# A change to a kernel

A Trainium2 kernel in raw Bass. Each change is traced through the code before it is run; then its result is given, and at the end why.

## The inputs

From the reference program:

~~~python
kernel_name = 'mk_seq_preln_d4_jaxref_r8_82fd76'
~~~

The reference program's inputs, by name, type and shape:

~~~text
L0_attn_x: float32 [2, 1024, 256]
L0_attn_Wq: float32 [256, 256]
L0_attn_bq: float32 [256]
L0_attn_Wk: float32 [256, 256]
L0_attn_bk: float32 [256]
L0_attn_Wv: float32 [256, 256]
L0_attn_bv: float32 [256]
L0_attn_Wo: float32 [256, 256]
L0_attn_bo: float32 [256]
L0_ffn_in_gamma: float32 [256]
L0_ffn_in_beta: float32 [256]
L0_ffn_agg_w: float32 [256, 256]
L0_ffn_agg_b: float32 [256]
L0_ffn_pn_gamma: float32 [256]
L0_ffn_pn_beta: float32 [256]
L0_ffn_d1_w: float32 [256, 1024]
L0_ffn_d1_b: float32 [1024]
L0_ffn_d2_w: float32 [1024, 256]
L0_ffn_d2_b: float32 [256]
L0_ffn_bc_w: float32 [256, 256]
L0_ffn_bc_b: float32 [256]
L0_ffn_gate_w: float32 [256, 256]
L0_ffn_gate_b: float32 [256]
L0_ffn_out_gamma: float32 [256]
L0_ffn_out_beta: float32 [256]
L1_attn_Wq: bfloat16 [4, 256, 256]
L1_attn_bq: bfloat16 [4, 256]
L1_attn_Wk: bfloat16 [4, 256, 256]
L1_attn_bk: bfloat16 [4, 256]
L1_attn_Wv: bfloat16 [4, 256, 256]
L1_attn_bv: bfloat16 [4, 256]
L1_attn_Wo: bfloat16 [4, 256, 256]
L1_attn_bo: bfloat16 [4, 256]
L1_ffn_w_norm: float32 [256]
L1_ffn_w_router: float32 [256, 32]
L1_ffn_w_gate: float32 [32, 256, 176]
L1_ffn_w_up: float32 [32, 256, 176]
L1_ffn_w_down: float32 [32, 176, 256]
L1_ffn_sw_gate: float32 [256, 704]
L1_ffn_sw_up: float32 [256, 704]
L1_ffn_sw_down: float32 [704, 256]
L1_ffn_w_shared_gate: float32 [256, 1]
L2_attn_ln_w: float32 [256]
L2_attn_ln_b: float32 [256]
L2_attn_in_proj_w: float32 [1288, 256]
L2_attn_dt_bias: float32 [8]
L2_attn_A_log: float32 [8]
L2_attn_Dp: float32 [8]
L2_attn_norm_w: float32 [512]
L2_attn_out_proj_w: float32 [256, 512]
L2_attn_fc1_w: float32 [1024, 256]
L2_attn_fc1_b: float32 [1024]
L2_attn_fc2_w: float32 [256, 1024]
L2_attn_fc2_b: float32 [256]
L2_ffn_gate_w: float32 [8, 256]
L2_ffn_expert_gate: float32 [8, 176, 256]
L2_ffn_expert_up: float32 [8, 176, 256]
L2_ffn_expert_down: float32 [8, 256, 176]
L2_ffn_shared_gate: float32 [352, 256]
L2_ffn_shared_up: float32 [352, 256]
L2_ffn_shared_down: float32 [256, 352]
L3_attn_w_qkvz: float32 [8192, 256]
L3_attn_w_ba: float32 [64, 256]
L3_attn_conv_w: float32 [6144, 1, 4]
L3_attn_A_log: float32 [32]
L3_attn_dt_bias: float32 [32]
L3_attn_norm_weight: float32 [64]
L3_attn_w_out: float32 [256, 2048]
L3_ffn_w_gate_up: float32 [2048, 256]
L3_ffn_w_proj: float32 [256, 1024]
~~~

## The kernel

This version passes the check below. Parts that the changes do not touch are left out, as marked.

~~~python
import numpy as np
from contextlib import ExitStack
import concourse.bass as bass
from concourse import mybir
FIRST_STAGE, LAST_STAGE = 0, 7
F32 = mybir.dt.float32
BF16 = mybir.dt.bfloat16
I32 = mybir.dt.int32
U32 = mybir.dt.uint32
ALU = mybir.AluOpType
ACT = mybir.ActivationFunctionType
AX = mybir.AxisListType
P = 128
B, S, H = 2, 1024, 256
T = B * S
NT = T // P
KC = H // P
BANK = 512
# ... lines 19 to 24 left out
        self.hT = sb("h_normT", [P, KC, T])
# ... lines 26 to 28 left out
        self.ps = es.enter_context(nc.psum_tensor("ps", [P, 8, BANK], F32))
# ... lines 30 to 84 left out
        h_ready, turned, copied = ph.sem("h"), ph.sem("turned"), ph.sem("copied")
# ... lines 86 to 124 left out
def attention0(core):
    nc, ps, hT, dram = core.nc, core.ps, core.hT, core.dram
    with Phase(core, "a0") as ph:
# ... lines 128 to 130 left out
        wo = ph.sb("wo", [P, HF0, PA0, H])
# ... lines 132 to 156 left out
        NPF = len(pairs) // HF0
# ... lines 158 to 160 left out
        NVW = NT // 2
        beside = {5 * n + 4: n for n in range(NPF + NVW)}
# ... lines 163 to 203 left out
            def project(n):
                f, i, c = pairs[n]
                bank = 2 * (n % 4) if f == 0 else 6
                if f == 0 and n >= 4:
                    pe.wait_ge(rotd, 2 * (n - 4) + 2)
                if f == 1:
                    pe.wait_ge(rotd, 2 * n)
                pe.wait_ge(wload1 if f else wload0, 16)
                for s in range(2):
                    for k in range(KC):
                        last = pe.matmul(ps[:, bank + s, :], wqk[:, f, k, 2 * c + s, :], hT[:, k, i * BANK:(i + 1) * BANK],
                                         start=(k == 0), stop=(k == KC - 1))
                last.then_inc(proj, 1)
# ... lines 217 to 285 left out
            def values(n):
                w, kt = rounds[n]
                f, b, qb, p = windows[w]
                c0 = first_col(w, kt)
                if kt == 0 and w >= 2:
                    pe.wait_ge(o_norm, w - 1)
                for s in range(4):
                    if s % 2 == 0:
                        pe.wait_ge(probs, 2 * n + s // 2 + 1)
                    head = 8 * f + 2 * s + p
                    last = pe.matmul(ps[strips(s), 6 + w % 2, c0:BANK], v[:, b * NQ + kt, head * VS:head * VS + VW],
                                     prob[:, (2 * n + s // 2) % 3, s % 2, c0:BANK], start=(kt == 0), stop=(kt == last_kt(w)),
                                     tile_position=(0, VW * s))
                    if s % 2:
                        last.then_inc(pv_done, 1)
# ... lines 301 to 370 left out
            def values(n):
                dve.wait_ge(vproj, n + 1)
                if n == 0:
                    dve.wait_ge(const2, 16 * 4)
                d = v[:, 2 * n:2 * n + 2, 0:NH0 * VS].rearrange("p t (h d) -> p t h d", d=VS)[:, :, :, 0:D0]
                for j in range(2):
                    last = dve.tensor_tensor(d[:, j], ps[:, 6 + n % 2, j * H:(j + 1) * H].rearrange("p (h d) -> p h d", d=D0),
                                             bv[:].rearrange("p (h d) -> p h d", d=D0), ALU.add)
                last.then_inc(v_done, 1)
# ... lines 380 to 411 left out
    wo = np.zeros((P, HF0, PA0, H), np.float32)
# ... lines 413 to 415 left out
        rows = slice(f * P, (f + 1) * P)
# ... lines 417 to 447 left out
def thought0(core):
    nc, ps, hT, dram = core.nc, core.ps, core.hT, core.dram
    with Phase(core, "f0") as ph:
# ... lines 451 to 469 left out
        HALF = NT // B
# ... lines 471 to 565 left out
        def _(dve):
# ... lines 567 to 616 left out
            def finish(b):
                tiles = range(b * HALF, (b + 1) * HALF)
# ... lines 619 to 667 left out
    nc, ps, hT, dram = core.nc, core.ps, core.hT, core.dram
# ... lines 669 to 870 left out
    ps, hT = core.ps, core.hT
    for b, tb in enumerate(blocks):
# ... lines 873 to 897 left out
def route1(core, rows_in, wv, gidx, sgu, sd, sgate, wgu, wd):
    nc, ps, hT, dram, x1 = core.nc, core.ps, core.hT, core.dram, core.h
    with Phase(core, "r1") as ph:
        wn, wr = ph.sb("wn", [P, H]), ph.sb("wr", [P, KC, E1 + 1])
        before, base = ph.sb("before", [P, P]), ph.sb("base", [P, E1])
# ... lines 903 to 923 left out
        HALF = NT // 2
# ... lines 925 to 1004 left out
        def _(dve):
# ... lines 1006 to 1047 left out
            rows = base[:].unsqueeze(1).broadcast_to([P, NT, E1])
# ... lines 1049 to 1079 left out
def expert_rows1(core, rows_in, rows_out, wgu, wd):
    nc, ps, dram = core.nc, core.ps, core.dram
    with Phase(core, "e1") as ph:
# ... lines 1083 to 1087 left out
        turned, xT_ready, gu, silu_ready, hid_ready, down, y_ready = (
            ph.sem(n) for n in ("turned", "xT", "gu", "silu", "hid", "down", "y"))
# ... lines 1090 to 1167 left out
    nc, ps = core.nc, core.ps
# ... lines 1169 to 1243 left out
def affine_norm2(core):
    nc, ps, dram, h = core.nc, core.ps, core.dram, core.h
    with Phase(core, "n2") as ph:
# ... lines 1247 to 1249 left out
        load, stat, aggr, std_ready, own_dve, x_h, centred, scaled, h_ready, turned, copied = (
# ... lines 1251 to 1302 left out
    nc, ps, hT, dram = core.nc, core.ps, core.hT, core.dram
# ... lines 1304 to 1312 left out
        upto, after = ph.sb("upto", [P, P]), ph.sb("after", [P, P])
# ... lines 1314 to 1574 left out
    nc, ps, hT, dram = core.nc, core.ps, core.hT, core.dram
# ... lines 1576 to 1649 left out
def experts2(core):
    nc, ps, hT, dram = core.nc, core.ps, core.hT, core.dram
    NTB = T // BANK
    with Phase(core, "e2") as ph:
# ... lines 1654 to 1660 left out
        rest, part = ph.sb("rest", [P, NT, E2]), ph.sb("part", [P, NT, E2], BF16)
        wT = ph.sb("wT", [P, T], BF16)
        silu, hid = ph.sb("silu", [P, 2, BANK]), ph.sb("hid", [P, 2, RC2, BANK])
        (load_r, load, const, logit, ex_in, ex_r, own_dve, w_r, turned, wT_r, gu, silu_r, wsp, hid_r, down, x_added) = (
            ph.sem(n) for n in ("load_r", "load", "const", "logit", "ex_in", "ex", "own_dve", "w", "turned", "wT", "gu", "silu", "wsp",
                                "hid", "down", "x"))
# ... lines 1667 to 1808 left out
NH3, DK3, CH3 = 32, 64, 64
PAIRS3 = NH3 // 2
TAPS3 = 4
NC3 = S // CH3
HALF = CH3
# ... lines 1814 to 1832 left out
def gates3(core, ct, beta, gl, eg, egr, gcs):
    nc, ps, hT, dram = core.nc, core.ps, core.hT, core.dram
    with Phase(core, "b3") as ph:
# ... lines 1836 to 1843 left out
        part = lambda n: ps[:, 0:B, 0:NC3 * 2 * PAIRS3].rearrange("p b (c w i) -> p b c w i", c=NC3, w=2)[:, :, :, n, :]
# ... lines 1845 to 1852 left out
        def _(pe):
# ... lines 1854 to 1867 left out
            for i, m in enumerate((UPTO, AFTER)):
                for a in range(2):
                    for h in range(2):
                        own, to = slice(64 * h, 64 * h + 64), (h + a) % 2
# ... lines 1872 to 1907 left out
def heads3(core, ct, beta, gl, eg, egr, gcs):
    nc, ps, hT, dram = core.nc, core.ps, core.hT, core.dram
    with Phase(core, "h3") as ph:
        w, wz, wo = ph.sb("w", [P, 3, KC, P]), ph.sb("wz", [P, KC, P]), ph.sb("wo", [P, H])
# ... lines 1912 to 1915 left out
        cv = ph.sb("cv", [P, 3, S])
        zs = ph.sb("zs", [P, 2, S])
        qsq = ph.sb("qsq", [P, 2, S])
        ka = [ph.sb(f"ka{n}", [P, NC3, 2, HALF]) for n in range(2)]
        vk = core.h[:].rearrange("p t n -> p (t n)").rearrange("p (b c a n) -> p b c a n", b=2, c=NC3, a=2)
        gm, dec, xT, mT, wc, u_, pT, st = (compact(n) for n in ("gm", "dec", "xT", "mT", "wc", "u", "pT", "st"))
        y, xx = ph.sb("y", [P, NC3, DB2]), ph.sb("xx", [P, 2, NC3, DB2])
        qe = [ph.sb(f"qe{b}", [P, NC3, HALF]) for b in range(2)]
        nT, sq = compact("nT"), compact("sq")
        o = ph.sb("o", [P, S])
        ssr, sse, rec, bep, kds, sqv = (ph.sb(n, [P, NC3]) for n in ("ssr", "sse", "rec", "bep", "kds", "sqv"))
# ... lines 1927 to 1935 left out
        names = ("load", "wkload", "wqload", "wvload", "wzload", "woload", "const", "proj", "ev", "pz", "zv", "cvd", "gmd", "trk", "trv", "ksqd", "own", "ssed",
                 "sqvr", "bepd", "kdd", "kev", "vev", "seg", "decd", "dbd", "egp", "egx", "qed", "qsqd", "kk", "ntd", "atd",
                 "ncd", "nqd", "ndd", "sub", "xmd", "xdd", "nx", "yd", "y4d", "xy", "xd", "tt", "xtx", "uwp", "wd", "ud", "wk", "mtd", "ptd",
                 "sp", "sd", "loc", "op", "od", "sqod", "sqa", "msp", "lnd", "rsd", "rz", "ond", "yp", "xa")
        (load, wkload, wqload, wvload, wzload, woload, const, proj, ev, pz, zv, cv_d, gm_d, trk, trv, ksq_d, own, sse_d,
         sqv_r, bep_d, kd_d, k_ev, v_ev, seg, dec_d, db_d, eg_p, egx, qe_d, qsq_d, kk, nt_d, at_d,
         nc_d, nq_d, nd_d, sub, xm_d, xd_d, nx, y_d, y4_d, xy, x_d, tt, xtx, uw_p, w_d, u_d, wk, mt_d, pt_d,
# ... lines 1943 to 1953 stand in the diff
        grp = lambda g: slice(GC3 * g, GC3 * (g + 1))
        half = lambda g: slice(BANK * g, BANK * (g + 1))
        quarter = lambda r: slice(32 * r, 32 * r + 32)
        side = lambda r: slice(32 * (r % 2), 32 * (r % 2) + 32)
# ... lines 1958 to 1960 left out
        parted = lambda v: v.rearrange("p (j a) n -> p a j n", a=2)
        each = lambda v: v.rearrange("p (j a) -> p a j", a=2)
        turned = lambda n: ps[:, n:n + 2, :].rearrange("p a (j n) -> p a j n", n=HALF)
# ... lines 1964 to 1968 left out
        by_parity = lambda v: each(v).unsqueeze(3).broadcast_to([P, 2, GC3, HALF])
        tap = lambda pr, kind, n: cw[:, at(pr), kind, n:n + 1].rearrange("p o n -> p (o n)")
        QSCALE = DK3 * 1e-3
# ... lines 1972 to 1985 left out
        def _(sp):
            def load_w(pr, kind):
                sp.dma_start(w[:, kind], dram["d3_w"][at(pr), :, kind].rearrange("o p k n -> (o p) k n")).then_inc((wkload, wqload, wvload)[kind], 16)
            def load_wz(pr):
# ... lines 1990 to 2023 stand in the diff
            def gates(f):
                n, pr, b = f
# ... lines 2026 to 2028 left out
            def scaled(f):
                n, pr, b = f
                for g in range(2):
                    pool.wait_ge(bep_d, n + 1)
                    pool.wait_ge(dec_d, 2 * n + 2)
                    pool.tensor_tensor(dec[:, grp(g), :], dec[:, grp(g), :], per_chunk(bep[:, grp(g)]), ALU.mult).then_inc(db_d, 1)
            def solve(f):
# ... lines 2036 to 2041 left out
                for k in range(DB3 - 1):
# ... lines 2043 to 2045 left out
                    part = tmp[:, 0:below * left].rearrange("p (i c) -> p i c", c=left)
# ... lines 2047 to 2056 left out
            def gated(t):
                n, pr, b = t
                for g in range(2):
                    pool.wait_ge(o_d, 2 * n + 2)
                    pool.wait_ge(zv, 2 * n + g + 1)
# ... lines 2062 to 2069 left out
            def start(f, p):
# ... lines 2071 to 2076 left out
                scaled(f)
                solve(f)
                sided(f)
                gates(p)
# ... lines 2081 to 2089 stand in the diff
                    gates(p)
            def end(t):
                squares(t)
# ... lines 2093 to 2095 left out
        def _(pe):
            pe.wait_ge(const, 3)
            def hold(sem, value):
                pe.wait_ge(sem, value)
                pe.nop(nofuse=True)
            def pair(out, lhsT, rhs, start=True, stop=True):
# ... lines 2102 to 2121 stand in the diff
                for k in range(KC):
# ... lines 2123 to 2141 stand in the diff
                for a in range(2):
                    pe.matmul(ps[:, A3 + a, :], identb[:], flat(notyet[:]), start=True, stop=False)
                for a in range(2):
                    for h in range(2):
                        to = cross(h, a)
                        last = pe.matmul(ps[rows(to), A3 + a, :], ct[rows(h), AFTER][:, rows(h)], parted(gm[rows(h)])[:, a], start=False,
                                         stop=True, tile_position=(64 * h, 64 * to))
                last.then_inc(seg, 1)
            def decay_upto(f):
                for g in range(2):
                    pe.matmul(ps[:, A3 + g, :], ct[:, SUM], flat(gm[:, grp(g), :]), start=True, stop=True).then_inc(eg_p, 1)
            def key_products(f, g):
                for c in range(GC3 * g, GC3 * (g + 1)):
                    for h in range(2):
                        to = cross(h, c)
                        last = pe.matmul(ps[rows(to), KK[g] + c % 2, c % GC3 // 2 * P:(c % GC3 // 2 + 1) * P], cv[rows(h), 0, c * CH3:(c + 1) * CH3],
                                         cv[rows(h), 0:2, c * CH3:(c + 1) * CH3], start=True, stop=True, tile_position=(64 * h, 64 * to))
                last.then_inc(kk, 1)
            def mean_square(t):
                n = t[0]
# ... lines 2162 to 2186 stand in the diff
            def inverse_above(f):
                hold(x_d, 2 * f[0] + 2)
                hold(y4_d, 2 * f[0] + 2)
                little(ABOVEB, lambda r, c: y[quarter(r), c, :], lambda r, c: xx[quarter(r), 1, c, :], ABOVE).then_inc(tt, 1)
# ... lines 2191 to 2197 stand in the diff
                decay(f)
                hold(cv_d, 6)
                hold(dec_d, 2)
                key_products(f, 0)
                hold(k_ev, 1)
# ... lines 2203 to 2219 stand in the diff
                inverse_above(f)
            def key_side(t, u, f):
                n, pr, b = u
                def values_and_keys(g):
                    for c in range(GC3 * g, GC3 * (g + 1)):
                        last = pair(lambda r: ps[r, UW[g] + c % 2, c % GC3 // 2 * P:(c % GC3 // 2 + 1) * P],
                                    lambda r: xT[r, c, :], lambda r: vk[r, b, c, :, :])
                    last.then_inc(uw_p, 1)
                def key_sums(g):
                    hold(w_d, 2 * n + g + 1)
                    hold(u_d, 2 * n + g + 1)
                    for c in range(GC3 * g, GC3 * (g + 1)):
                        for h in range(2):
                            to = cross(h, c)
# ... lines 2234 to 2245 stand in the diff
                hold(v_ev, n + 1)
                if t:
                    hold(s_d, (NC3 - 1) * n)
# ... lines 2249 to 2261 left out
                if f:
                    pe.wait_ge(at_d, 2 * f[0] + 1)
                    decay_upto(f)
                hold(mt_d, 2 * n + 2)
                hold(pt_d, 2 * n + 2)
# ... lines 2267 to 2326 stand in the diff
                        for h in range(2):
                            own = cross(h, c)
                            last = pe.matmul(ps[rows(h), D3 + c % 2, 0:HALF], ka[b][rows(own), c, 0, :], u_[rows(own), c, :],
# ... lines 2330 to 2355 left out
                res = lambda h, c: ps[rows(1 - h), C3 + c % 2, c // 2 * HALF:(c // 2 + 1) * HALF]
                if first == 0:
                    within(0)
                for c in range(first, last):
                    if c >= 1:
                        across(c)
# ... lines 2362 to 2368 stand in the diff
            def late(t, u, f, p):
                states(t, u, f, p, CUT, NC3)
            def end(t):
                n = t[0]
                pe.wait_ge(xa, 4 * n + 4)
# ... lines 2374 to 2381 stand in the diff
            start((0, 0, 0), (1, 0, 1))
            first_step = (None, (0, 0, 0), (1, 0, 1), (2, 1, 0))
            early(*first_step)
            late(*first_step)
            early((0, 0, 0), (1, 0, 1), (2, 1, 0), (3, 1, 1))
            with pe.Fori(0, PAIRS3 - 2) as i:
# ... lines 2388 to 2399 left out
        def _(act):
            act.wait_ge(load, 32)
            def projected(p, m):
                n, pr, b = p
                kind, tb = m // 2, m % 2
                act.wait_ge(proj, 6 * n + m + 1)
                src = ps[:, PROJ[m], :]
                if m == 2 and not (isinstance(n, int) and n == 0):
                    act.wait_ge(qe_d, 2 * n)
                    act.wait_ge(qsq_d, 2 * n)
                act.activation(raw[:, kind, half(tb)], src, ACT.Copy)
                act.activation(cv[:, kind, half(tb)], src, ACT.Copy, scale=tap(pr, kind, TAPS3 - 1)).then_inc(ev, 1)
            def gate_logits(u, tb):
                n, pr, b = u
                act.wait_ge(pz, 2 * n + tb + 1)
                act.activation(zs[:, b, half(tb)], ps[:, GATE[tb], :], ACT.Sigmoid).then_inc(zv, 1)
            def key_squares(f):
                n = f[0]
                act.wait_ge(trk, n + 1)
                act.activation(flat(ksq[:]), ps[:, B3:B3 + 2, :].rearrange("p a n -> p (a n)"), ACT.Square).then_inc(ksq_d, 1)
            def root_logs(f):
                act.wait_ge(sse_d, f[0] + 1)
                act.activation(sqv[:], sse[:], ACT.Ln).then_inc(sqv_r, 1)
            def roots(f):
                n = f[0]
                act.wait_ge(sqv_r, 2 * n + 1)
                act.activation(sqv[:], sqv[:], ACT.Exp, scale=0.5).then_inc(sqv_r, 1)
            def decays(f):
                n = f[0]
                act.wait_ge(seg, n + 1)
                for a in range(2):
                    act.activation(parted(dec)[:, a], ps[:, A3 + a, :].rearrange("p (j n) -> p j n", n=HALF), ACT.Exp).then_inc(dec_d, 1)
            def decays_upto(f):
                n, pr, b = f
# ... lines 2434 to 2446 stand in the diff
                for r in range(4):
                    act.activation(y[quarter(r), :, :], nT[quarter(r), :, side(r)], ACT.Copy).then_inc(nc_d, 1)
            def logs(t):
                n = t[0]
                for g in range(2):
                    act.wait_ge(ms_p, 2 * n + g + 1)
                    act.activation(flat(rs[:, grp(g), :]), ps[:, MEAN[g], :], ACT.Ln, bias=ct[:, EPSO]).then_inc(lnd, 1)
            def norms(t):
                n = t[0]
                for g in range(2):
                    act.wait_ge(lnd, 2 * n + g + 1)
                    act.activation(flat(rs[:, grp(g), :]), flat(rs[:, grp(g), :]), ACT.Exp, scale=-0.5).then_inc(rs_d, 1)
            def inverse_pieces(f):
                n = f[0]
                act.wait_ge(nx, 2 * n + 2)
                for r in (1, 3):
                    act.activation(y[quarter(r), :, :], small(BELOWB)[quarter(r)], ACT.Copy).then_inc(y4_d, 1)
                act.wait_ge(x_d, 2 * n + 2)
                for r in range(4):
                    act.activation(xT[quarter(r), :, side(r)], xx[quarter(r), 1, :, :], ACT.Copy).then_inc(xtx, 1)
                act.preload_act_table(ACT.Exp)
                act.wait_ge(tt, n + 1)
                for r in (0, 2):
                    act.activation(xT[quarter(r), :, DB2:HALF], small(ABOVEB)[quarter(r)], ACT.Copy, scale=-1.0).then_inc(xtx, 1)
            def start(f, p):
                for m in range(6):
                    projected(f, m)
                key_squares(f)
                decays(f)
                compacted(f)
# ... lines 2477 to 2483 stand in the diff
            def step(t, u, f, p):
                n, pr, b = u
                def parts(g):
                    act.wait_ge(uw_p, 2 * n + g + 1)
                    act.activation(parted(wc[:, grp(g), :]), wide(UW[g])[:, :, :, 1, :], ACT.Copy).then_inc(w_d, 1)
                    act.activation(parted(u_[:, grp(g), :]), wide(UW[g])[:, :, :, 0, :], ACT.Copy).then_inc(u_d, 1)
# ... lines 2490 to 2497 stand in the diff
                    act.wait_ge(wk, 2 * n + g + 1)
                    act.activation(parted(mT[:, grp(g), :]), wide(UW[g])[:, :, :, 0, :], ACT.Copy).then_inc(mt_d, 1)
# ... lines 2500 to 2502 left out
                if p:
                    projected(p, 0)
                    projected(p, 1)
# ... lines 2506 to 2508 left out
                    logs(t)
                if f:
# ... lines 2511 to 2523 stand in the diff
            def outputs(t, u):
                n = u[0]
                chunks = lambda v, a: v.rearrange("p (j a n) -> p a j n", a=2, n=CH3)[:, a]
                for a in range(2):
                    act.wait_ge(o_p, NC3 * n + NC3 - 1 + a)
                    if t and a == 0:
                        act.wait_ge(y_p, 4 * t[0] + 4)
                    src = ps[:, C3 + a, :].rearrange("p (j n) -> p j n", n=CH3)
                    act.activation(chunks(o[:], a), src, ACT.Copy).then_inc(o_d, 1)
                    act.activation(chunks(sqo, a), src, ACT.Square).then_inc(sqo_d, 1)
# ... lines 2534 to 2538 left out
        def _(dve):
            LINKS = 3
            dve.wait_ge(load, 32)
            def convolve(p, e):
                n, pr, b = p
                kind, back = e // 3, e % 3 + 1
                dve.wait_ge(ev, 6 * n + 2 * kind + 2)
                if back >= 2:
                    dve.wait_ge(cv_d, 9 * n + e)
                d = cv[:, kind, back:S]
                dve.scalar_tensor_tensor(out=d, in0=raw[:, kind, 0:S - back], scalar=tap(pr, kind, TAPS3 - 1 - back), in1=d,
                                         op0=ALU.mult, op1=ALU.add).then_inc(cv_d, 1)
            def keys(f):
# ... lines 2552 to 2561 left out
                dve.tensor_tensor(parted(ka[b][:, :, 0, :]), turned(B3), by_parity(kds[:]), ALU.mult).then_inc(kd_d, 1)
                dve.tensor_tensor(parted(vk[:, b, :, 1, :]), turned(B3), by_parity(scal(eg, pr, b)), ALU.mult).then_inc(k_ev, 1)
            def values(f):
# ... lines 2565 to 2571 stand in the diff
                dve.wait_ge(kk, 2 * n + g + 1)
                dve.wait_ge(db_d, 2 * n + g + 1)
                dve.tensor_tensor(parted(nT[:, grp(g), :]), src[:, :, :, 0, :], parted(dec[:, grp(g), :]), ALU.mult).then_inc(nt_d, 1)
                dve.tensor_tensor(parted(ka[b][:, grp(g), 1, :]), src[:, :, :, 1, :], parted(dec[:, grp(g), :]), ALU.mult).then_inc(at_d, 1)
# ... lines 2576 to 2586 left out
            def decayed_queries(f):
                n, pr, b = f
                for g in range(2):
                    dve.wait_ge(cv_d, 9 * n + 6)
                    dve.wait_ge(egx, 2 * n + g + 1)
                    dve.tensor_tensor(flat(qe[b][:, grp(g), :]), flat(qe[b][:, grp(g), :]), cv[:, 1, half(g)], ALU.mult).then_inc(qe_d, 1)
# ... lines 2593 to 2601 left out
            def add(t, k):
                n, pr, b = t
                dve.wait_ge(y_p, 4 * n + k + 1)
                xs = core.x[:, NQ * b + 2 * k:NQ * b + 2 * k + 2, :]
                dve.tensor_tensor(xs, ps[:, POUT[k], :].rearrange("p (t n) -> p t n", t=2), xs, ALU.add).then_inc(xa, 1)
            def masked(f):
                dve.wait_ge(nx, 2 * f[0] + 1)
                dve.tensor_tensor(y[:], small(YB), ct[:, MLO].unsqueeze(1).broadcast_to([P, NC3, DB2]), ALU.mult).then_inc(y_d, 1)
            def refined(f, k):
                dve.wait_ge(xy, 2 * f[0] + k + 1)
                dve.tensor_tensor(xx[:, k], xx[:, k], small((ZB, ZTB)[k]), ALU.subtract).then_inc(x_d, 1)
            def start(f, p):
                dve.sem_inc(xa, 4)
# ... lines 2615 to 2623 left out
                for e in range(6):
                    convolve(p, e)
# ... lines 2626 to 2628 left out
                for k in range(2):
                    refined(f, k)
# ... lines 2631 to 2636 stand in the diff
                    dve.wait_ge(mt_d, 2 * n + g + 1)
                    dve.wait_ge(qe_d, 2 * n + g + 1)
                    dve.tensor_tensor(parted(pT[:, grp(g), :]), wide(UW[g])[:, :, :, 1, :], parted(qe[b][:, grp(g), :]), ALU.add).then_inc(pt_d, 1)
                    if f and g == 0:
                        decayed(f, 1)
                for q in range(NC3 - 1):
                    dve.wait_ge(s_p, (NC3 - 1) * n + q + 1)
                    if q == 0:
                        last = dve.tensor_copy(st[:, 1, :], ps[:, D3, 0:HALF])
                    else:
# ... lines 2647 to 2680 stand in the diff
                for k in range(4):
                    add(t, k)
            run(dve, start, step, end)
def layout_attention3(a):
    g = lambda n: a["L3_attn_" + n]
    w = g("w_qkvz").reshape(PAIRS3, 2, 4, DK3, H)[:, :, [1, 0, 2, 3]]
# ... lines 2687 to 2718 left out
class Quantize3:
# ... lines 2720 to 2723 left out
        self.w, self.hi, self.lo = (ph.sb(f"t3_{n}", [P, WQ3], BF16) for n in ("w", "hi", "lo"))
        self.mean, self.thr = ph.sb("t3_mean", [P, WQ3 // GRP3]), ph.sb("t3_thr", [P, WQ3 // GRP3])
        self.scale = ph.sb("t3_scale", [P, WQ3 // GRP3], BF16)
# ... lines 2727 to 2729 left out
    def transfers(self, sp):
        piece = lambda ap, i: ap[:, bass.ds(i * WQ3, WQ3)]
# ... lines 2732 to 2742 left out
    def quantize(self, dve, i):
        raw, w, hi, lo, mean, scale, thr = self.raw, self.w, self.hi, self.lo, self.mean, self.scale, self.thr
# ... lines 2745 to 2770 left out
def turn3(core, wgu, wp, hp):
    nc, ps = core.nc, core.ps
    NG = NGU3 * H
    PIECES = 3
    with Phase(core, "q3") as ph:
        hi = ph.sb("hi", [P, W3], BF16)
        identb = ph.sb("identb", [P, P], BF16)
        loads = [ph.sem(f"load{i}") for i in range(PIECES)]
        idb, turned, copied, split = (ph.sem(n) for n in ("idb", "turned", "copied", "split"))
# ... lines 2780 to 2783 left out
        def _(sp):
            for i, load in enumerate(loads):
                piece = slice(i * W3 // PIECES, (i + 1) * W3 // PIECES)
# ... lines 2787 to 2801 left out
        def _(pe):
            pe.wait_ge(idb, 1)
            NU = len(turns) // 4
            for u in range(NU):
# ... lines 2806 to 2809 left out
                for j in range(4):
                    kind, i, k = turns[4 * u + j]
# ... lines 2812 to 2815 left out
        def _(act):
            for u in range(len(turns) // 4):
                kind, i, k = turns[4 * u]
# ... lines 2819 to 2825 left out
def mlp3(core, wgu, wp, hp):
    nc, ps = core.nc, core.ps
    NTB = T // BANK
    with Phase(core, "g3") as ph:
# ... lines 2830 to 2835 left out
        def _(pe):
            for tb in range(NTB + 1):
                if tb < NTB:
                    for m in range(MC3):
# ... lines 2840 to 2842 left out
                        for s in range(2):
                            for i in range(KC * PARTS3):
                                k, part = i // PARTS3, i % PARTS3
# ... lines 2846 to 2868 left out
        def _(act):
# ... lines 2870 to 2875 left out
            def root(q):
                act.wait_ge(ssum, q + 1)
                act.activation(std[:, 4 * q:4 * q + 4], ps[:, 4, 0:4], ACT.Sqrt, bias=core.eps[:, 2:3],
                               scale=1.0 / HID3).then_inc(std_r, 1)
# ... lines 2880 to 2911 left out
def layout_ternary3(a):
    rows = lambda w: w.reshape(-1, P, w.shape[1]).transpose(1, 0, 2).reshape(P, -1)
# ... lines 2914 to 2945 left out
~~~

## The check

Each version is built for the chip and then run in the instruction-level simulator with its race detector on. The run must end, and the outputs must be finite and agree with the reference within bounds. A version can fail by a data race, a semaphore race, a deadlock, NaN or inf, wrong values, a read of memory that it has not written, or a refusal by the build. The simulator fills memory that was never written with NaN and refuses most reads of bytes that still belong to an earlier tile.

## Change 1, to the kernel above

~~~diff
--- before.py
+++ after.py
@@ -1943,11 +1943,12 @@
          s_p, s_d, loc, o_p, o_d, sqo_d, sqa, ms_p, lnd, rs_d, rz, on_d, y_p, xa) = (ph.sem(n) for n in names)
         block = ph.block()
         A3, B3, C3, D3 = 0, 2, 4, 6
-        PROJ = (B3, B3 + 1, A3, A3 + 1, A3, A3 + 1)
+        GC4, HB = NC3 // 4, BANK // 2
+        PROJ = (B3, B3 + 1, A3, A3 + 1, B3 + 1, B3)
         GATE = (B3, B3)
-        YB, ZB, ZTB, BELOWB, ABOVEB = B3 + 1, A3 + 1, A3, A3 + 1, D3 + 1
+        YB, ZB, ZTB, BELOWB, ABOVEB = B3, A3 + 1, B3 + 1, A3 + 1, D3 + 1
         MEAN = (A3, A3 + 1)
-        POUT = (B3, B3 + 1, A3, B3 + 1)
+        POUT = (B3 + 1, B3 + 1, A3, A3)
         UW = (D3, C3)
         KK = (A3, B3)
         rows = lambda h: slice(64 * h, 64 * h + 64)
@@ -1990,34 +1991,35 @@
                 sp.dma_start(wz[:], dram["d3_w"][at(pr), :, 3].rearrange("o p k n -> (o p) k n")).then_inc(wzload, 16)
             def load_wo(pr):
                 sp.dma_start(wo[:], dram["d3_wo"][at(pr)].rearrange("o p n -> (o p) n")).then_inc(woload, 16)
-            def after_kinds(p):
+            def after_kind(p, kind):
                 n, pr, b = p
-                for kind in range(3):
-                    sp.wait_ge(proj, 6 * n + 2 * kind + 2)
-                    load_w(pr + 1, kind)
+                sp.wait_ge(proj, 6 * n + 2 * kind + 2)
+                load_w(pr + 1, kind)
             def start(f, p):
                 sp.dma_start(cw[:], dram["d3_cw"]).then_inc(load, 16)
                 sp.dma_start(nw[:], dram["d3_nw"]).then_inc(load, 16)
                 for kind in range(3):
                     load_w(0, kind)
                 load_wz(0)
-                after_kinds(p)
+                for kind in range(3):
+                    after_kind(p, kind)
             def step(t, u, f, p):
                 n, pr, b = u
-                if b == 0 and t:
-                    if p:
-                        sp.wait_ge(proj, 6 * p[0] + 2)
-                    else:
-                        sp.wait_ge(pz, 4 * pr)
-                    load_wz(pr)
                 if b == 1:
                     if p:
                         sp.wait_ge(proj, 6 * p[0] + 1)
                     else:
                         sp.wait_ge(y_p, 8 * pr)
                     load_wo(pr)
-                    if p and not (isinstance(pr, int) and pr == PAIRS3 - 2):
-                        after_kinds(p)
+                    more = p and not (isinstance(pr, int) and pr == PAIRS3 - 2)
+                    if more:
+                        after_kind(p, 0)
+                        after_kind(p, 1)
+                    if f:
+                        sp.wait_ge(pz, 4 * pr + 4)
+                        load_wz(pr + 1)
+                    if more:
+                        after_kind(p, 2)
             run(sp, start, step, lambda t: None)
         @block.gpsimd
         def _(pool):
@@ -2081,9 +2083,11 @@
             def step(t, u, f, p):
                 if t:
                     squares(t)
+                if f:
+                    scaled(f)
+                if t:
                     gated(t)
                 if f:
-                    scaled(f)
                     solve(f)
                     sided(f)
                 if p:
@@ -2102,20 +2106,25 @@
                 for h in range(2):
                     last = pe.matmul(out(rows(h)), lhsT(rows(h)), rhs(rows(h)), start=start, stop=stop, tile_position=(64 * h, 64 * h))
                 return last
-            def little(n, lhsT, rhs, tiles):
+            def little(n, lhsT, rhs, tiles, beside=None):
                 for c in range(NC3):
+                    if beside and c % GC4 == 0:
+                        beside(c // GC4)
                     for r, to in tiles:
                         last = pe.matmul(ps[quarter(to), n, c * DB2:(c + 1) * DB2], lhsT(r, c), rhs(r, c), start=True, stop=True,
                                          tile_position=(32 * r, 32 * to))
                 return last
-            def project(p, m):
+            def project(p, m, piece=None):
                 n, pr, b = p
                 kind, tb = m // 2, m % 2
-                pe.wait_ge((wkload, wqload, wvload)[kind], 16 * pr + 16)
-                for k in range(KC):
-                    last = pe.matmul(ps[:, PROJ[m], :], w[:, kind, k, :], hT[:, k, b * S + tb * BANK:b * S + (tb + 1) * BANK],
+                if piece in (None, 0):
+                    pe.wait_ge((wkload, wqload, wvload)[kind], 16 * pr + 16)
+                lo, hi = (0, BANK) if piece is None else (piece // 2 * HB, piece // 2 * HB + HB)
+                for k in range(KC) if piece is None else (piece % 2,):
+                    last = pe.matmul(ps[:, PROJ[m], lo:hi], w[:, kind, k, :], hT[:, k, b * S + tb * BANK + lo:b * S + tb * BANK + hi],
                                      start=(k == 0), stop=(k == KC - 1))
-                last.then_inc(proj, 1)
+                if piece in (None, 3):
+                    last.then_inc(proj, 1)
             def project_z(u, tb):
                 n, pr, b = u
                 pe.wait_ge(wzload, 16 * pr + 16)
@@ -2123,19 +2132,19 @@
                     last = pe.matmul(ps[:, GATE[tb], :], wz[:, k, :], hT[:, k, b * S + tb * BANK:b * S + (tb + 1) * BANK],
                                      start=(k == 0), stop=(k == KC - 1))
                 last.then_inc(pz, 1)
-            def turn(kind):
+            def turn(kind, bank):
                 for c in range(NC3):
                     for h in range(2):
                         to = cross(h, c)
-                        last = pe.matmul(ps[rows(to), B3 + c % 2, c // 2 * HALF:(c // 2 + 1) * HALF], cv[rows(h), kind, c * CH3:(c + 1) * CH3],
+                        last = pe.matmul(ps[rows(to), bank + c % 2, c // 2 * HALF:(c // 2 + 1) * HALF], cv[rows(h), kind, c * CH3:(c + 1) * CH3],
                                          ct[rows(h), I64], start=True, stop=True, tile_position=(64 * h, 64 * to))
                 return last
             def turn_keys(f):
                 hold(cv_d, 9 * f[0] + 3)
-                turn(0).then_inc(trk, 1)
+                turn(0, B3).then_inc(trk, 1)
             def turn_values(f):
                 hold(cv_d, 9 * f[0] + 9)
-                turn(2).then_inc(trv, 1)
+                turn(2, A3).then_inc(trv, 1)
             def decay(f):
                 n = f[0]
                 hold(gm_d, 2 * n + 2)
@@ -2162,25 +2171,29 @@
                 for g in range(2):
                     pe.wait_ge(sqa, 2 * n + g + 1)
                     pe.matmul(ps[:, MEAN[g], :], ct[:, BLK], sqo[:, half(g)], start=True, stop=True).then_inc(ms_p, 1)
+            def out_part(t, k, j):
+                n, pr, b = t
+                if j == 0:
+                    pe.wait_ge(woload, 16 * pr + 16)
+                    pe.wait_ge(on_d, 2 * n + k // 2 + 1)
+                tile = 2 * k + j
+                last = pe.matmul(ps[:, POUT[k], j * H:(j + 1) * H], o[:, tile * P:(tile + 1) * P], wo[:], start=True, stop=True)
+                if j == 1:
+                    last.then_inc(y_p, 1)
             def project_out(t, k):
-                n, pr, b = t
-                pe.wait_ge(woload, 16 * pr + 16)
-                pe.wait_ge(on_d, 2 * n + k // 2 + 1)
                 for j in range(2):
-                    tile = 2 * k + j
-                    last = pe.matmul(ps[:, POUT[k], j * H:(j + 1) * H], o[:, tile * P:(tile + 1) * P], wo[:], start=True, stop=True)
-                last.then_inc(y_p, 1)
-            DIAGONAL = [(r, r) for r in range(4)]
+                    out_part(t, k, j)
+            DIAGONAL, FIRST = [(r, r) for r in range(4)], [(0, 0), (2, 2)]
             BELOW, ABOVE = [(0, 1), (2, 3)], [(1, 0), (3, 2)]
-            def inverse_y(f):
+            def inverse_y(f, beside=None):
                 hold(xd_d, 2 * f[0] + 1)
-                little(YB, lambda r, c: nT[quarter(r), c, side(r)], lambda r, c: xx[quarter(r), 0, c, :], DIAGONAL).then_inc(nx, 1)
-            def inverse_z(f):
+                little(YB, lambda r, c: nT[quarter(r), c, side(r)], lambda r, c: xx[quarter(r), 0, c, :], DIAGONAL, beside).then_inc(nx, 1)
+            def inverse_z(f, beside=None):
                 hold(y_d, f[0] + 1)
                 hold(xd_d, 2 * f[0] + 2)
-                little(ZB, lambda r, c: xx[quarter(r), 1, c, :], lambda r, c: y[quarter(r), c, :], DIAGONAL).then_inc(xy, 1)
-            def inverse_zt(f):
-                little(ZTB, lambda r, c: y[quarter(r), c, :], lambda r, c: xx[quarter(r), 1, c, :], DIAGONAL).then_inc(xy, 1)
+                little(ZB, lambda r, c: xx[quarter(r), 1, c, :], lambda r, c: y[quarter(r), c, :], FIRST, beside).then_inc(xy, 1)
+            def inverse_zt(f, beside=None):
+                little(ZTB, lambda r, c: y[quarter(r), c, :], lambda r, c: xx[quarter(r), 1, c, :], DIAGONAL, beside).then_inc(xy, 1)
             def inverse_below(f):
                 hold(x_d, 2 * f[0] + 1)
                 little(BELOWB, lambda r, c: nT[quarter(r), c, side(r + 1)], lambda r, c: xx[quarter(r), 0, c, :], BELOW).then_inc(nx, 1)
@@ -2191,7 +2204,7 @@
             def start(f, p):
                 for m in range(6):
                     if m in (4, 5):
-                        pe.wait_ge(ev, m - 1)
+                        pe.wait_ge(ev, 2 if m == 4 else 1)
                     project(f, m)
                 hold(ev, 6)
                 turn_keys(f)
@@ -2203,17 +2216,17 @@
                 key_products(f, 1)
                 hold(at_d, 1)
                 decay_upto(f)
-                hold(at_d, 2)
+                hold(egx, 2)
                 turn_values(f)
-                hold(v_ev, 1)
-                pe.wait_ge(egx, 2)
+                pe.wait_ge(at_d, 2)
                 for m in range(6):
+                    if m == 2:
+                        pe.wait_ge(v_ev, 1)
                     if m in (4, 5):
-                        pe.wait_ge(ev, 6 + m - 1)
+                        pe.wait_ge(ev, 8 if m == 4 else 7)
                     project(p, m)
-                pe.wait_ge(ev, 8)
+                hold(ev, 12)
                 inverse_y(f)
-                hold(ev, 12)
                 inverse_z(f)
                 inverse_zt(f)
                 inverse_below(f)
@@ -2234,12 +2247,13 @@
                             last = pe.matmul(ps[rows(to), UW[g] + c % 2, c % GC3 // 2 * P:(c % GC3 // 2 + 1) * P], wc[rows(h), c, :],
                                              ka[b][rows(h), c, :, :], start=True, stop=True, tile_position=(64 * h, 64 * to))
                     last.then_inc(wk, 1)
+                if f:
+                    hold(ev, 6 * f[0] + 6)
+                    hold(x_d, 2 * n + 2)
+                    turn_keys(f)
                 if t:
                     hold(xa, 4 * n)
-                    hold(zv, 2 * n)
                 if f:
-                    turn_keys(f)
-                    hold(x_d, 2 * n + 2)
                     hold(y4_d, 2 * n + 2)
                     decay(f)
                 hold(xtx, 6 * n + 6)
@@ -2267,60 +2281,60 @@
             def states(t, u, f, p, first, last):
                 n, pr, b = u
                 def beside(c):
-                    if p and c in (0, 1):
-                        if c == 0:
-                            pe.wait_ge(at_d, 2 * f[0] + 2)
-                        project(p, c)
+                    if c == 0 and p:
+                        pe.wait_ge(at_d, 2 * f[0] + 2)
+                        project(p, 0)
+                    if c == 1 and p:
+                        project(p, 1)
                     if c == 2 and t:
                         pe.wait_ge(egx, 2 * n + 4 if f else 2 * n + 2)
                         mean_square(t)
-                    if c == 3 and f:
+                    if c == 3:
                         if p:
-                            hold(ev, 6 * p[0] + 2)
-                        else:
-                            hold(at_d, 2 * f[0] + 2)
-                        turn_values(f)
-                    if p and c in (4, 5):
+                            pe.wait_ge(ev, 6 * p[0] + 1)
+                        elif f:
+                            pe.wait_ge(at_d, 2 * f[0] + 2)
+                        project_z(u, 0)
+                    if c in (4, 5) and p:
                         if t:
                             pe.wait_ge(lnd, 2 * t[0] + c - 3)
                         else:
                             pe.wait_ge(egx, 2 * f[0] + 2)
                         project(p, c - 2)
-                    if t and c in (6, 7):
-                        if f:
-                            pe.wait_ge(v_ev, f[0] + 1)
-                        project_out(t, c - 6)
-                    if p and c in (8, 9):
-                        pe.wait_ge(ev, 6 * p[0] + c - 5)
-                        project(p, c - 4)
-                    if c == 10:
-                        if t:
-                            pe.wait_ge(xa, 4 * n + 1)
-                        else:
-                            pe.wait_ge(v_ev, f[0] + 1)
-                        project_z(u, 0)
-                    if c == 11:
-                        if f:
-                            hold(xa, 4 * n + 2) if t else hold(v_ev, f[0] + 1)
-                            inverse_y(f)
-                        if t:
-                            pe.wait_ge(ev, 6 * p[0] + 5) if p else pe.wait_ge(lnd, 2 * t[0] + 1)
-                            project_out(t, 2)
-                    if c == 12:
-                        if f:
-                            hold(ev, 6 * p[0] + 6) if p else hold(lnd, 2 * t[0] + 2)
-                            inverse_z(f)
+                    if c == 6 and t:
+                        if p:
+                            pe.wait_ge(ev, 6 * p[0] + 2)
+                        project_out(t, 0)
+                    if c == 7:
                         pe.wait_ge(zv, 2 * n + 1)
                         project_z(u, 1)
+                    if c == 8 and t:
+                        pe.wait_ge(xa, 4 * n + 1)
+                        project_out(t, 1)
+                    if c == 9 and f:
+                        hold(ev, 6 * p[0] + 4) if p else hold(lnd, 2 * t[0] + 2)
+                        turn_values(f)
+                    if c == 10 and f:
+                        if p:
+                            pe.wait_ge(xa, 4 * n + 2) if t else pe.wait_ge(ev, 6 * p[0] + 2)
+                        hold(zv, 2 * n + 2)
+                        inverse_y(f, (lambda k: project(p, 4, k)) if p else None)
+                    if c == 11 and t:
+                        pe.wait_ge(v_ev, f[0] + 1) if f else pe.wait_ge(lnd, 2 * t[0] + 2)
+                        project_out(t, 2)
+                    if c == 12 and f:
+                        hold(v_ev, f[0] + 1)
+                        inverse_z(f, (lambda k: project(p, 5, k)) if p else None)
                     if c == 13:
+                        if t:
+                            pe.wait_ge(xa, 4 * n + 3)
                         if f:
-                            hold(xa, 4 * n + 3) if t else hold(ev, 6 * p[0] + 5)
-                            inverse_zt(f)
-                            inverse_below(f)
-                        if t:
-                            pe.wait_ge(xa, 4 * n + 2)
+                            hold(ev, 6 * p[0] + 5) if p else hold(xa, 4 * n + 2)
+                            inverse_zt(f, (lambda k: out_part(t, 3, k // 2) if k % 2 else None) if t else None)
+                        elif t:
                             project_out(t, 3)
                     if c == 14 and f:
+                        inverse_below(f)
                         inverse_above(f)
                 def within(c):
                     if c < NC3 - 1:
@@ -2362,7 +2376,7 @@
                     if c < NC3 - 1:
                         within(c + 1)
                     beside(c)
-            CUT = 10
+            CUT = 8
             def early(t, u, f, p):
                 key_side(t, u, f)
                 states(t, u, f, p, 0, CUT)
@@ -2374,8 +2388,12 @@
                 pe.wait_ge(zv, 2 * n + 2)
                 mean_square(t)
                 for k in range(4):
-                    if k >= 2:
-                        pe.wait_ge(lnd, 2 * n + 2) if k == 2 else pe.wait_ge(xa, 4 * n + 6)
+                    if k == 1:
+                        pe.wait_ge(xa, 4 * n + 5)
+                    if k == 2:
+                        pe.wait_ge(lnd, 2 * n + 2)
+                    if k == 3:
+                        pe.wait_ge(xa, 4 * n + 7)
                     project_out(t, k)
                 pe.wait_ge(xa, 4 * UNITS3 + 4)
             last = PAIRS3 - 1
@@ -2434,13 +2452,12 @@
                 for g in range(2):
                     act.wait_ge(eg_p, 2 * n + g + 1)
                     act.activation(flat(qe[b][:, grp(g), :]), ps[:, A3 + g, :], ACT.Exp).then_inc(egx, 1)
-            def query_squares(f, t=None):
+            def query_squares(f, h, t=None):
                 n, pr, b = f
                 if t:
                     act.wait_ge(sqa, 2 * t[0] + 2)
                 act.wait_ge(cv_d, 9 * n + 6)
-                for h in range(2):
-                    act.activation(qsq[rows(1 - h), b, :], cv[rows(h), 1, :], ACT.Square, scale=QSCALE).then_inc(qsq_d, 1)
+                act.activation(qsq[rows(1 - h), b, :], cv[rows(h), 1, :], ACT.Square, scale=QSCALE).then_inc(qsq_d, 1)
             def compacted(f):
                 n, pr, b = f
                 act.wait_ge(nt_d, 2 * n + 2)
@@ -2477,7 +2494,8 @@
                 decays_upto(f)
                 root_logs(f)
                 roots(f)
-                query_squares(f)
+                for h in range(2):
+                    query_squares(f, h)
                 for m in range(6):
                     projected(p, m)
                 inverse_pieces(f)
@@ -2490,8 +2508,10 @@
                 if f:
                     key_squares(f)
                     decays(f)
-                parts(0)
-                parts(1)
+                for g in range(2):
+                    parts(g)
+                    if f:
+                        query_squares(f, g, t)
                 if f:
                     act.wait_ge(sse_d, f[0] + 1)
                 for g in range(2):
@@ -2511,13 +2531,14 @@
                     roots(f)
                 if t:
                     norms(t)
-                if f:
-                    query_squares(f, t)
+                gate_logits(u, 0)
                 if p:
-                    for m in range(2, 6):
-                        projected(p, m)
-                for tb in range(2):
-                    gate_logits(u, tb)
+                    projected(p, 2)
+                    projected(p, 3)
+                gate_logits(u, 1)
+                if p:
+                    projected(p, 4)
+                    projected(p, 5)
                 if f:
                     inverse_pieces(f)
                 outputs(t, u)
@@ -2565,7 +2586,7 @@
                 n, pr, b = f
                 dve.wait_ge(trv, n + 1)
                 dve.wait_ge(sqv_r, 2 * n + 2)
-                dve.tensor_tensor(parted(vk[:, b, :, 0, :]), turned(B3), by_parity(sqv[:]), ALU.mult).then_inc(v_ev, 1)
+                dve.tensor_tensor(parted(vk[:, b, :, 0, :]), turned(A3), by_parity(sqv[:]), ALU.mult).then_inc(v_ev, 1)
             def decayed(f, g):
                 n, pr, b = f
                 src = wide(KK[g])
@@ -2631,6 +2652,7 @@
             def step(t, u, f, p):
                 n, pr, b = u
                 if f:
+                    convolve(f, 6)
                     keys(f)
                     decayed(f, 0)
                 for g in range(2):
@@ -2647,34 +2669,33 @@
                         last = dve.scalar_tensor_tensor(out=st[:, q + 1, :], in0=st[:, q, :], scalar=scal(gcs, pr, b)[:, q:q + 1],
                                                         in1=ps[:, D3 + q % 2, 0:HALF], op0=ALU.mult, op1=ALU.add)
                     last.then_inc(s_d, 1)
-                    if f and q in (0, 2, 3):
-                        convolve(f, {0: 6, 2: 7, 3: 8}[q])
-                    if f and q == 1:
+                    if f and q == 0:
                         diagonals(f)
                         gather(f)
-                    if f and q == 4:
+                    if f and q == 1:
                         decayed_queries(f)
-                    if f and q == 5:
-                        values(f)
+                    if f and q in (2, 3):
+                        convolve(f, q + 5)
                     if t and q == 5:
                         gate(t, 0)
-                    if t and q in (7, 8):
-                        add(t, q - 7)
-                    if t and q == 8:
+                    if t and q in (7, 9):
+                        add(t, (q - 7) // 2)
+                    if t and q == 9:
                         gate(t, 1)
                     if f and q == 10:
                         for k in range(2):
                             scatter(f, k)
+                        values(f)
                     if f and q == 11:
                         masked(f)
                     if t and q == 12:
                         add(t, 2)
-                    if f and q in (12, 13):
-                        refined(f, q - 12)
+                    if f and q in (13, 14):
+                        refined(f, q - 13)
                     if t and q == 14:
                         add(t, 3)
-                    if p and q in (6, 7, 9, 11, 13, 14):
-                        convolve(p, (6, 7, 9, 11, 13, 14).index(q))
+                    if p and q in (4, 6, 8, 11, 12, 14):
+                        convolve(p, (4, 6, 8, 11, 12, 14).index(q))
             def end(t):
                 for g in range(2):
                     gate(t, g)
~~~

### Trace

1. Diff, in order.
- Bank tables: PROJ[4], PROJ[5] go to banks 3, 2; YB=2, ZTB=3, POUT=(3,3,0,0). ZB=1 and BELOWB=1 stay.
- SP: `after_kind` is split; `load_wz(pr + 1)` moves to b==1 behind `pz`.
- Pool: `scaled(f)` goes before `gated(t)`.
- PE helpers: `little` gains `beside`, `project` gains pieces, `turn` gains a bank (values in A3), `out_part`, and FIRST for `inverse_z`.
- PE start, key_side, states, CUT=8, end: order and waits.
- ACT: `query_squares` per half behind `parts`; gate logits between projections.
- DVE: values read A3; convolutions, adds and refinements move in q.

2. Start. `project(f,4)` writes bank 3, last held by m=1: `ev` 2. m=5 writes bank 2: `ev` 1. `turn_values` writes banks 0, 1 after `hold(egx, 2)`, which ends the decay_upto reads. p: m=0,1 write banks 2,3 after `at_d` 2 (KK[1] read). m=2,3 need `v_ev` 1. m=4 needs p's second eviction, 6+2=8; m=5 needs 7. `hold(ev, 12)` frees all four before the inverse. Does the earlier egx hold wait on work behind it? `decays_upto` needs `nt_d` 2, hence kk 2, and eg_p, all issued earlier. It closes.

3. `inverse_z` writes only quadrants 0 and 2 of bank 1, while `refined` subtracts `small(ZB)` on all partitions. Is that a read of unwritten memory or a wrong value? Quadrants 1 and 3 hold `turn_values` results (in start, `project(p,3)`), which fill all 512 columns with finite values and are complete before `xy`. The polluted part is xx[:,0] in quarters 1 and 3. Its later reader is `inverse_below`, with BELOW rows r=0 and r=2 only; `inverse_pieces`, `inverse_zt` and `inverse_above` read xx[...,1]. The next unit's `inverse_y` does read all quarters of xx[:,0], after `scatter`, whose body is left out. The preceding code already left nonzero lower blocks there, and Y's masked lower block needs those rewritten; an upper block left over would affect only columns that MLO appears to remove. No fault is shown.

4. `project` in pieces: piece 0 is columns 0..255, k=0, start; piece 1 is k=1, stop; pieces 2, 3 are columns 256..511. By the Trainium skill's PSUM page a start clears bits over the whole bank but not data, so piece 2 cannot spoil the finished half. The interleaved `little` matmuls go to another bank (2 beside 3, then 1 beside 2). With NC3=16 and GC4=4, beside runs k=0..3, so `proj` rises once. For `out_part`, k=1 and 3 give j=0 and 1, and `y_p` rises once.

5. key_side with f. `turn_keys` takes banks 2, 3. From the second step on, their last contents are `project(.,5)` in 2 (`ev` 6f+6) and ZTB in 3 (`x_d` 2n+2). Decay takes 0, 1: out part 3 is freed by `hold(xa, 4n)`, BELOWB by `y4_d` 2n+2. The dropped `hold(zv, 2n)`: the preceding step held `zv` fully before `inverse_y`. In the last step f is absent, but `hold(xtx, 6n+6)` follows ACT's waits on `x_d` and its BELOWB reads.

6. States, middle step, banks.
- c0,1: project into 2,3 after `at_d` 2f+2. c2: means in 0,1 after egx.
- c3: gate 0 in 2 after `ev` 6p+1. c4,5: project into 0,1 after each `lnd`.
- c6: out 0 in 3 after `ev` 6p+2. c7: gate 1 in 2 after `zv` 2n+1. c8: out 1 in 3 after xa 4n+1.
- c9: values in 0,1 after `ev` 6p+4. c10: Y in 2 after `zv` 2n+2, project 4 in 3 after xa 4n+2.
- c11: out 2 in 0 after `v_ev`. c12: Z in 1 after `v_ev`, project 5 in 2 after `y_d`.
- c13: ZT in 3 after `ev` 6p+5, out 3 in 0 after xa 4n+3. c14: below in 1 after `x_d` 2f+1.
Start adds 4 to xa, so add(t,k) brings 4(n-1)+4+k+1 = 4n+k+1. Every constant matches.

7. Can these waits form a cycle? PE issues `across(c)` before `beside(c)`, so DVE link q needs PE's `beside` only to c=q-1, and `s_d` rises before the link's extra work. gate(t,0) at q5 serves c6. add 0 at q7 needs c6 and serves c8. add 1 at q9 needs c8 and serves c10. values at q10 needs c9; scatter and values serve c10, c11. masked q11 needs c10; add 2 at q12 needs c11; refined 0 at q13 needs c12; refined 1 and add 3 at q14 need c13. No arrow points back. ACT: gate 0 (c3), projected 2, 3 (c4, c5; `qe_d` from q1), gate 1 (c7), projected 4, 5 (c10, c12). That is PE's order.

8. Is cv or raw of kind 2 overwritten too early? Convolutions e=6,7,8 run first, at q2 and q3; `turn_values` at c9 holds `cv_d` 9f+9. Project 4 follows, and ACT writes only after its `proj`; matmuls complete in program order by the Trainium skill's TensorE page. The e=0..5 of p begin at q4, so counts stay 9 per unit. Kind 1 is guarded by `qe_d` and `qsq_d` 2n.

9. `query_squares` before the second `parts`: its `sqa` 2t+2 comes from Pool's `squares(t)`, first in the step and fed by the preceding ACT step. The body is left out, but Pool's call order shows no dependence on this step's wk. `qsq[..., b]` is overwritten only after that read. Pool's earlier `scaled(f)` needs bep and decays, not `gated(t)`; gated's o_d and zv belong to the preceding step.

10. zs is indexed by b. gate_logits(u) overwrites what gated(u-2) read in the preceding step; Pool's subsequent `squares(t)` feeds `sqa`, then means, then `lnd`, before ACT gets there. That closes in the last step too.

11. SP: `pz` 4pr+4 is both units' gates, so wz is no longer read when pair pr+1 lands; `wzload` 16(pr+1)+16 gates its user. f is absent only on the last unit, so there are still PAIRS3 loads. The order proj 6p+2, 6p+4, pz, proj 6p+6 matches c1, c5, c7, c12.

12. End and short steps. With p absent, c9 uses `lnd` 2t+2, c13 uses xa 4n+2 for bank 3, and c3 uses `at_d`. In end: out 1 waits 4n+5 and out 3 4n+7, each matching its predecessor's add; out 2 waits `lnd`. DVE gates both halves before adding, so nothing waits backwards.

13. Weighing: no order, count or bank clash is found. The riskiest new access is `refined` reading the unwritten quadrants of ZB; it closes on BELOW = [(0, 1), (2, 3)], which never uses the spoiled quarters. Residual risk lies in left-out bodies such as `scatter`, `gather` and `squares`. The forecast is a pass.

Verdict before the run: it passes the check (chance of passing: 82 in 100).

### Result

The version passed the check. It also gave the right result on a Trainium2 chip.

## Why change 1 passed

A near version deadlocked:

~~~text
DeadlockException: Deadlock detected!
simulate(): machine quiescent with 9 timeline(s) still parked — deadlock:
  Core 0: PE waits for DVE, DVE waits for PE.
  The program has branches, so an instruction said to be still to come may never run.
  Core 0: PE is stuck at I-16235 (EventSemaphore, just after kernel.py:2140): h3_xa (Sem165) is 7 and must be >= 8. DVE I-19817 (TensorTensor, kernel.py:2628) adds 1 on each pass of its loop, and DVE is stuck in that loop at I-19947; 23 more instructions would add to it.
[cut]
~~~

From that version to this one:

~~~diff
--- before.py
+++ after.py
@@ -1944,5 +1944,5 @@
         block = ph.block()
         A3, B3, C3, D3 = 0, 2, 4, 6
-        GC4 = NC3 // KC
+        GC4, HB = NC3 // 4, BANK // 2
         PROJ = (B3, B3 + 1, A3, A3 + 1, B3 + 1, B3)
         GATE = (B3, B3)
@@ -2115,16 +2115,15 @@
                                          tile_position=(32 * r, 32 * to))
                 return last
-            def part(p, m, k):
+            def project(p, m, piece=None):
                 n, pr, b = p
                 kind, tb = m // 2, m % 2
-                if k == 0:
+                if piece in (None, 0):
                     pe.wait_ge((wkload, wqload, wvload)[kind], 16 * pr + 16)
-                last = pe.matmul(ps[:, PROJ[m], :], w[:, kind, k, :], hT[:, k, b * S + tb * BANK:b * S + (tb + 1) * BANK],
-                                 start=(k == 0), stop=(k == KC - 1))
-                if k == KC - 1:
+                lo, hi = (0, BANK) if piece is None else (piece // 2 * HB, piece // 2 * HB + HB)
+                for k in range(KC) if piece is None else (piece % 2,):
+                    last = pe.matmul(ps[:, PROJ[m], lo:hi], w[:, kind, k, :], hT[:, k, b * S + tb * BANK + lo:b * S + tb * BANK + hi],
+                                     start=(k == 0), stop=(k == KC - 1))
+                if piece in (None, 3):
                     last.then_inc(proj, 1)
-            def project(p, m):
-                for k in range(KC):
-                    part(p, m, k)
             def project_z(u, tb):
                 n, pr, b = u
@@ -2320,5 +2319,5 @@
                             pe.wait_ge(xa, 4 * n + 2) if t else pe.wait_ge(ev, 6 * p[0] + 2)
                         hold(zv, 2 * n + 2)
-                        inverse_y(f, (lambda k: part(p, 4, k)) if p else None)
+                        inverse_y(f, (lambda k: project(p, 4, k)) if p else None)
                     if c == 11 and t:
                         pe.wait_ge(v_ev, f[0] + 1) if f else pe.wait_ge(lnd, 2 * t[0] + 2)
@@ -2326,5 +2325,5 @@
                     if c == 12 and f:
                         hold(v_ev, f[0] + 1)
-                        inverse_z(f, (lambda k: part(p, 5, k)) if p else None)
+                        inverse_z(f, (lambda k: project(p, 5, k)) if p else None)
                     if c == 13:
                         if t:
~~~

The easiest place to break is the count of `beside` calls in `little`, because three calls with different needs share it. The printed `NC3 = S // CH3` gives 16, so `GC4 = NC3 // 4` is 4 and `if beside and c % GC4 == 0` fires at c = 0, 4, 8, 12, passing k = 0 to 3.

Beside `inverse_zt`, k = 1 and 3 issue `out_part(t, 3, 0)` and `out_part(t, 3, 1)`, and only j == 1 raises `y_p`. The split `project` likewise needs piece 3 for its single `proj` increment.

The near version had `GC4 = NC3 // KC`, which is 8. Its k was only 0 and 1: enough for its `part`, but `out_part` ran with j = 0 alone. `y_p` therefore stopped at 3 for unit 0, while `add(t, 3)` waits for 4. With 4 from start plus three adds, `h3_xa` is 7. PE at unit 2 needs 4·2 = 8 in `hold(xa, 4 * n)`, which is the message's value. The message names PE and DVE; that the DVE wait is the `y_p` one is likely, from the code.

The rule, from the code: every piece that carries an increment must be reached. Splitting columns is sound by the Trainium skill's PSUM page: a start clears bits, not data, so piece 2 leaves the finished half intact.

The trace in hindsight. The forecast was right. Step 4 decided it: k = 0 to 3, so `proj` rises once and `out_part` gets j = 0 and 1. That is the count the near version broke. Steps 5 to 7 and 12 close the bank reuse and the order of waits. One detail in step 8 is false: `convolve(f, 6)` runs at the head of the step, before `keys(f)`, and only e = 7 and 8 run at q2 and q3. Its conclusion stands, since all three still come before `turn_values` and its hold on `cv_d` 9f+9.

Step 13 ranked the unwritten quadrants of ZB as riskiest. Step 3's remark on the next unit's `inverse_y` rested on the unprinted `scatter` and on what MLO "appears to remove". Step 9 leaned on the unprinted `squares`. The simulator pass settles these doubts for the checker, and the right result on the chip shows no harm there in that run.

To carry over. When one helper's callback count serves several callers, recompute the indices it passes and check that each caller reaches the piece carrying its semaphore increment, above all when the divisor changes.
